# Two-batch transformer block: group norm, rotary biased attention, GELU feed-forward

A Trainium2 kernel in raw Bass, and a series of changes to it. Each change is traced through the code, then its result is given.

The kernel takes two batches of 512 tokens of width 192 through a group norm, a layer norm, a rotary attention with 12 heads and a position bias, a residual, a second layer norm and a GELU feed-forward layer. `schedule()` lays all work out as steps in `HEAD`, slots and `TAIL`; the tensor, GPSIMD and sync blocks walk `STEPS`, while the scalar and vector blocks walk `order(...)`, which moves some steps back by a slot or two. Matrix products go to eight PSUM banks, and the factors of several are split into a high and a low part to keep precision. Every handover between engines, and every reuse of a bank or an SBUF buffer, is ordered by explicit semaphores that count up. A `filled` semaphore per bank announces finished products, and named counts such as `exp_ok`, `attn_ok` and `n3l_ok` announce what the other engines have read or written.

## The inputs

The reference program's inputs, by name, type and shape:

~~~text
x: float32 [2, 16, 32, 192]
L0_conv_wq: float32 [192, 192]
L0_conv_bq: float32 [192]
L0_conv_wk: float32 [192, 192]
L0_conv_bk: float32 [192]
L0_conv_wv: float32 [192, 192]
L0_conv_bv: float32 [192]
L0_conv_wo: float32 [192, 192]
L0_conv_bo: float32 [192]
L0_conv_attn_biases: float32 [12, 2]
L0_conv_ln1_g: float32 [192]
L0_conv_ln1_b: float32 [192]
L0_conv_ln3_g: float32 [192]
L0_conv_ln3_b: float32 [192]
L0_conv_w1: float32 [192, 768]
L0_conv_b1: float32 [768]
L0_conv_w2: float32 [768, 192]
L0_conv_b2: float32 [192]
~~~

## The kernel

This version passes the check below. Parts that the changes do not touch are left out, as marked.

~~~python
import concourse.bass as bass
from concourse import mybir
from contextlib import ExitStack
fp32 = mybir.dt.float32
fp32r = mybir.dt.float32r
int32 = mybir.dt.int32
ALU = mybir.AluOpType
ACT = mybir.ActivationFunctionType
AX = mybir.AxisListType
P = 128
B, C, S, D = 2, 16, 32, 192
T = C * S
NT = T // P
NH, HD = 12, 16
F = 768
NF = F // P
GROUPS, GW = 32, D // 32
GJ = 4
NG = NH // GJ
EPS = 1e-5
KA, KB = P, D - P
DQK = 2 * D
ROW_BIAS, ROW_MAX, ROWS = 64, 98, 100
VW = 32
COL = {}
_at = 0
for _name, _n in (("ident", P), ("cos", NT * 4), ("sin", NT * 4), ("nsin", NT * 4), ("g1", 2), ("c1", 2), ("g3", 2), ("c3", 2), ("b1", NF), ("qscale", 1), ("low", 1), ("ca", 1), ("cb", 1), ("ab0", NH), ("ab1", NH)):
    COL[_name] = (_at, _at + _n)
    _at += _n
NSMALL = _at
NW = 3 * D + D + F
NWS = 3 * D + F
NROW = 3 * D + D + D
NPROB = 12
PER = GJ * NT
EXP_LAG = 24
WORK_BANKS, EXP_BANKS, MAX_BANKS = (0, 1), (2, 3, 4), (5, 6, 7)
def schedule():
    head = [("sum", 0, 0), ("gn", 0, 0), ("centre", 0, 0), ("sum", 0, 1), ("gn", 0, 1), ("var", 0, 0), ("scale", 0, 0)]
    head += [("stats1", 0, t) for t in range(NT)] + [("wbias", 0, 0), ("wsplit", 0, 0), ("wbias", 0, 2)]
    head += [("z1", 0, t) for t in range(NT)] + [("norm1", 0, c) for c in range(2)]
    head += [("sum", 1, 0), ("low1", 0, 0), ("low1", 0, 1), ("wbias", 0, 1), ("gn", 1, 0), ("centre", 1, 0)]
    head += [("proj", 0, 0), ("proj", 0, 1), ("sum", 1, 1), ("proj", 0, 2), ("proj", 0, 3), ("gn", 1, 1)]
    head += [("tr_qk", 0, 0), ("tr_qk", 0, 1), ("var", 1, 0), ("tr_qk", 0, 2)]
    head += [("stack", 0, i) for i in range(4)]
    slots = {}
    def put(k, *steps):
        slots.setdefault(k, []).extend(steps)
    units = NH * NT
    for k in range(B * units):
        b, u = divmod(k, units)
        put(k, ("max", b, u))
        if u % PER == PER - 1:
            put(k, ("split", b, u // PER))
            put(k + 2, ("maxrow", b, u // PER))
        put(EXP_LAG + k, ("exp", b, u))
        if u % GJ == GJ - 1:
            put(EXP_LAG + k + 2, *(("pv", b, u - GJ + 1 + j) for j in range(GJ)))
        if u % PER == PER - 1 and k < B * units - 1:
            put(EXP_LAG + k + 5, ("tr_o", b, u // PER))
    fill = [(1, ("stack", 0, 4)), (2, ("stack", 0, 5)), (3, ("stack", 0, 6)), (4, ("stack", 0, 7)),
            (3, ("proj", 0, NT)), (6, ("proj", 0, NT + 1)), (14, ("wsplit", 0, 1)), (0, ("scale", 1, 0)),
            (16, ("norm1", 1, 0)), (17, ("norm1", 1, 1)), (16, ("low1", 1, 0)), (17, ("low1", 1, 1)),
            (36, ("proj", 1, NT)), (39, ("proj", 1, NT + 1))]
    fill += [(7 + t, ("stats1", 1, t)) for t in range(NT)] + [(12 + t, ("z1", 1, t)) for t in range(NT)]
    fill += [(19 + 2 * n, ("proj", 1, n)) for n in range(NT)] + [(29 + 2 * n, ("tr_qk", 1, n)) for n in range(NG)]
    done = EXP_LAG + units
    fill += [(done + 16, ("tr_attn", 0, 0)), (done + 18, ("tr_attn", 0, 1)), (done + 21, ("out", 0, 0)),
             (done + 24, ("out", 0, 1)), (done + 38, ("norm3", 0, 0)), (done + 39, ("low3", 0, 0)),
             (done + 40, ("norm3", 0, 1)), (done + 41, ("low3", 0, 1))]
    fill += [(done + 26 + t, ("stats3", 0, t)) for t in range(NT)] + [(done + 32 + t, ("z3", 0, t)) for t in range(NT)]
    for k, step in fill:
        put(k, step)
    middle = sorted(((k, step) for k in slots for step in slots[k]), key=lambda at: at[0])
    up0, up1 = ([("up", b, n) for n in range(NF)] for b in range(B))
    tail = (up0[:2] + [("tr_o", B - 1, NG - 1)] + up0[2:3] + [("tr_attn", 1, c) for c in range(2)] + up0[3:5]
            + [("out", 1, n) for n in range(2)] + up0[5:] + [("stats3", 1, t) for t in range(NT)]
            + [("z3", 1, t) for t in range(NT)] + [("down", 0, n) for n in range(2)]
            + [("norm3", 1, 0), ("norm3", 1, 1), ("low3", 1, 0), ("low3", 1, 1)] + up1 + [("down", 1, n) for n in range(2)])
    return head, middle, tail
HEAD, SLOTS, TAIL = schedule()
MIDDLE = [step for _, step in SLOTS]
STEPS = HEAD + MIDDLE + TAIL
GROUP_LIST = [(b, g) for b in range(B) for g in range(NG)]
FILLING = ("wbias", "gn", "norm1", "norm3", "proj", "tr_qk", "stack", "maxrow", "pv", "tr_o", "tr_attn", "out", "up", "down")
def banks():
# ... lines 87 to 89 left out
    for at, step in enumerate(STEPS):
        kind, b, i = step
        if step == MIDDLE[0]:
            free = WORK_BANKS + EXP_BANKS
            given |= {k: last.get(k) for k in MAX_BANKS}
        elif step == ("exp", 0, 0):
            free = WORK_BANKS[1:]
            given |= {k: last.get(k) for k in EXP_BANKS}
        elif at == after_max + 1:
            free = free + MAX_BANKS
        elif step == TAIL[0]:
            free = tuple(range(8))
        if kind not in FILLING:
            continue
        if kind == "pv" and i % PER:
            for table in (bank, turn):
                table[step] = table[(kind, b, i - 1)]
# ... lines 107 to 119 left out
BANK, TURN, BEFORE, GIVEN, AFTER_MAX = banks()
LATER = {"act": {"norm1": 1, "tr_qk": 1, "maxrow": 1, "pv": 1, "tr_attn": 1, "norm3": 1, "stack": 1},
         "dve": {"proj": 1, "tr_qk": 2, "low1": 2, "low3": 2, "tr_o": 2, "out": 2}}
SLOT_OF = {step: k for k, step in SLOTS}
NEXT = {before: step for step, before in BEFORE.items()}
def order(engine):
    def at(slot_step):
        slot, step = slot_step
        product = (step[0].replace("low", "norm"), *step[1:])
        limit = SLOT_OF.get(NEXT.get(product), slot + 9)
        return max(slot, min(slot + LATER[engine].get(step[0], 0), limit))
    return HEAD + [step for _, step in sorted(SLOTS, key=at)] + TAIL
LOAD_AFTER = {}
# ... lines 133 to 137 left out
NTH = {}
# ... lines 139 to 143 left out
def build(nc, x, small, wa, wb, w2, rows, keyrows, out):
    ctx = ExitStack()
    with ctx:
        def sb(name, shape, dt=fp32):
            return ctx.enter_context(nc.sbuf_tensor(name, shape, dt))
        def sem(name):
            return ctx.enter_context(nc.semaphore(name))
# ... lines 151 to 197 left out
        ps = [ctx.enter_context(nc.psum_tensor(f"bank{i}", [P, T], fp32))[:, :] for i in range(8)]
        scr = nc.dram_tensor("qk_scratch", (B, NG, 2 * GJ, 3 * HD, T), fp32, kind="Internal").ap()
# ... lines 200 to 261 left out
        def wait_read(eng, step):
            kind, b, n = step
            if kind == "gn":
                eng.wait_ge((centred, vars_ok)[n], b + 1)
            else:
                eng.wait_ge(read[kind], NTH[step])
        def wait_filled(eng, step):
            eng.wait_ge(filled[BANK[step]], TURN[step])
        def col(name, rows_=slice(None)):
            return small_sb[rows_, COL[name][0]:COL[name][1]]
        def view(ap, *dims):
            return bass.AP(tensor=ap.tensor, offset=ap.offset, ap=[list(ap.ap[0]), *[list(d) for d in dims]])
        def work(step):
            return ps[BANK[step]]
        WRITES = 48
        ROPES = ([(0, 1), (0, 3)], [(0, 0), (0, 2)] + [(1, t) for t in range(NT)])
# ... lines 278 to 295 left out
        def wait_stacks(eng, b, h):
            if b == 0 and h < GJ:
                eng.wait_ge(stacked, 2 * (h + 1))
            else:
                eng.wait_ge(st_ok[h], 32 * (b + (h >= GJ)))
        def wait_pv(eng, i):
            g, u = divmod(i, PER)
            if u == PER - 1:
                wait_filled(eng, ("pv", g // NG, PER * (g % NG) + u))
            else:
                eng.wait_ge(pv_used, (PER - 1) * g + u + 1)
        PIECES = ((0, 3 * D, 0, col("g1")), (4 * D, 4 * D + F, 3 * D, col("g3")))
        def weights_low(eng, which):
            lo, hi, at, gain = PIECES[which]
            for w, high, dst, c in ((wa_sb, wa_h, wa_l, 0), (wb_sb, wb_h, wb_l, 1)):
                eng.wait_ge(wh_ok[which], c + 1)
                eng.scalar_tensor_tensor(out=dst[:, at:at + hi - lo], in0=w[:, lo:hi], scalar=gain[:, c:c + 1],
                                         in1=high[:, at:at + hi - lo].bitcast(fp32),
                                         op0=ALU.mult, op1=ALU.subtract).then_inc(wl_ok[which], 1)
        def scale(eng, b):
            eng.wait_ge(squared, b + 1)
            yv = view(y_sb[:, b], [D, NT], [GW, GROUPS], [1, GW])
            eng.tensor_tensor(yv, yv, view(stat_g[:, 1, :], [0, NT], [1, GROUPS], [0, GW]), ALU.mult)\
               .then_inc(gn_ok, 1)
        @block.sync
        def _(sp):
# ... lines 322 to 329 left out
            sp.dma_start(keyrows_sb[ROW_BIAS:ROWS, :], keyrows).then_inc(key_in, 16)
            sp.dma_start(w2_sb[:], w2).then_inc(w2_in, 16)
            sp.wait_ge(key_in, 16)
            sp.dma_start(k_st[ROW_BIAS:ROWS, :, :].bitcast(fp32),
                         view(keyrows_sb[ROW_BIAS:ROWS, :], [0, NH], [1, T])).then_inc(st_const, 16)
            def load_head(b, h):
                sp.wait_ge(scr_ok[h // GJ], WRITES * (b + (h >= GJ)))
                if b:
                    sp.wait_ge(exp_ok, PER * (h // GJ) + PER - GJ + h % GJ + 1)
                for st, at, step_, start in ((q_st, h % GJ, 0, 1), (k_st, GJ + h % GJ, 1, 0)):
                    src = scr[b, h // GJ, at, HD * start:HD * (start + 1), :]
                    src = bass.AP(tensor=src.tensor, offset=src.offset, ap=[[step_ * HD * T, 2], [T, 2 * HD], [1, T]])
                    sp.dma_start(st[0:ROW_BIAS, h, :].bitcast(fp32), src).then_inc(st_ok[h], 16)
            for step in STEPS:
                kind, b, n = step
                if kind == "tr_qk" and (b or n):
                    for src, ok, row, first in ((qk_h, h_ok, 1, 0), (qk_l, l_ok, 2, 0), (qk_l, l_ok, 0, GJ)):
                        sp.wait_ge(ok, NG * b + n + 1)
                        sp.dma_start(scr[b, n, first:, HD * row:HD * (row + 1), :],
                                     src[HD * first:P, n, :].bitcast(fp32)).then_inc(scr_ok[n], 16)
                for lb, lh in LOAD_AFTER.get(step, []):
                    load_head(lb, lh)
                if kind == "maxrow":
                    sp.wait_ge(mrow_ok, NG * b + n + 1)
                    for part in range(2):
                        dst = q_st[ROW_MAX + part:ROW_MAX + part + 1, GJ * n:GJ * (n + 1), :].bitcast(fp32)
                        sp.dma_start(dst, maxrow[GJ * part:GJ * (part + 1), :].bitcast(fp32)).then_inc(st_max[n], 16)
                if kind == "down":
                    sp.wait_ge(out_ok, 2 * b + n + 1)
# ... lines 359 to 361 left out
        def _(pool):
# ... lines 363 to 368 left out
            for part in range(2):
                pool.memset(sel[part][:].bitcast(fp32), 0.0).then_inc(sel_ok, 1)
            pool.wait_ge(sel_ok, 2)
            pool.wait_ge(small_in, 16)
            for part, k, first, apart, times in ((0, 0, 0, 2, 2), (1, 0, 1, 2, 2), (0, 1, 1, 1, 2), (1, 1, 0, 3, 2)):
                dst = view(sel[part][:, 64 * k + HD * first:], [2 * 64, GJ], [HD * apart, times], [1, HD])
                src = view(col("ident")[:, GJ * HD * k:], [HD, GJ], [0, times], [1, HD])
                pool.tensor_copy(dst, src).then_inc(sel_ok, 1)
            def rsqrt(dst, var, n):
                v = pool_v[:, 0:n]
                pool.tensor_scalar(v, var, EPS, None, ALU.add).then_inc(pool_v_ok, 1)
                pool.wait_ge(pool_v_ok, rstds + 1)
                pool.tensor_tensor(dst, v, half[:, 0:n], ALU.pow).then_inc(rstd_ok, 1)
                pool.wait_ge(rstd_ok, rstds + 1)
            for step in STEPS:
                kind, b, n = step
                if step == ("var", 1, 0):
                    pool.wait_ge(vars_ok, b + 1)
                    rsqrt(stat_g[:, 1, :], stat_g[:, 0, :], GROUPS)
                    rstds += 1
                if step == ("scale", 1, 0):
                    scale(pool, b)
                if step == ("wsplit", 0, 1):
                    lo, hi, at, gain = PIECES[1]
                    pool.wait_ge(wbias_ok, 3)
                    for c, (w, high, dst) in enumerate(((wa_sb, wa_h, wa_l), (wb_sb, wb_h, wb_l))):
                        pool.wait_ge(wh_ok[1], c + 1)
                        pool.tensor_scalar(w[:, lo:hi], w[:, lo:hi], gain[:, c:c + 1], None, ALU.mult)\
                            .then_inc(w_scaled, 1)
                        pool.wait_ge(w_scaled, c + 1)
                        pool.tensor_tensor(dst[:, at:at + hi - lo], w[:, lo:hi], high[:, at:at + hi - lo].bitcast(fp32),
                                           ALU.subtract).then_inc(wl_ok[1], 1)
                if kind == "proj" and (b, n) in ROPES[1]:
                    rope(pool, 1, b, n)
                if kind in ("stats1", "stats3") and n == NT - 1:
                    pool.wait_ge(stats_ok, b + 1 + (B if kind == "stats3" else 0))
                    rsqrt(rstd[:], mv[:, :, 1], NT)
                    rstds += 1
                if step in (("norm1", 1, 1), ("tr_qk", 1, NG - 1)):
                    b = int(kind == "tr_qk")
                    pool.wait_ge(centred, b + 1)
                    b2r = view(rows_sb[:, NROW - D:NROW], [0, NT], [1, D])
                    pool.tensor_tensor(x_sb[:, b], x_sb[:, b], b2r, ALU.add).then_inc(xb2_ok, 1)
                    pool.wait_ge(z_ok, NT * (b + 1))
                    bor = view(rows_sb[:, 3 * D:4 * D], [0, NT], [1, D])
                    pool.tensor_tensor(y_sb[:, b], y_sb[:, b], bor, ALU.add).then_inc(ybo_ok, 1)
                if kind == "z3" and n == 0:
                    pool.wait_ge(flat_ok, 2 * b + 2)
                    pool.wait_ge(xb2_ok, b + 1)
                    pool.tensor_tensor(x_sb[:, b], flat, x_sb[:, b], ALU.add).then_inc(res_ok, 1)
        @block.scalar
        def _(act):
            act.dma_start(small_sb[:], small).then_inc(small_in, 16)
            def weights_high(which):
                act.wait_ge(small_in, 16)
                lo, hi, at, gain = PIECES[which]
                for w, dst, c in ((wa_sb, wa_h, 0), (wb_sb, wb_h, 1)):
                    act.activation(dst[:, at:at + hi - lo], w[:, lo:hi], ACT.Copy, scale=gain[:, c:c + 1])\
                       .then_inc(wh_ok[which], 1)
            act.wait_ge(const_ok, 1)
            act.activation(sq[:, 0:1], mean_w[:, 0:1], ACT.Sqrt).then_inc(std_ok, 1)
            exps = 0
            for step in order("act"):
# ... lines 432 to 437 left out
                if step == ("var", 0, 0):
# ... lines 439 to 442 left out
                    weights_high(0)
                bias_heads = range(GJ) if step == ("wbias", 0, 2) else range(GJ + 2 * n, GJ + 2 * n + 2) if kind == "proj" and b == 0 and n < NT else ()
                if bias_heads:
                    act.wait_ge(coef_ok, 1)
                    act.wait_ge(key_in, 16)
                    for h in bias_heads:
                        act.activation(q_st[ROW_BIAS:ROW_MAX, h, :], keyrows_sb[ROW_BIAS:ROW_MAX, :], ACT.Copy,
                                       scale=coef[ROW_BIAS:ROW_MAX, 3, h:h + 1]).then_inc(st_bias, 1)
                if step == ("wsplit", 0, 1):
                    weights_high(1)
                if kind in ("norm1", "norm3"):
                    wait_filled(act, step)
                    if b:
                        wait_filled(act, ("proj", 0, NT + 1) if kind == "norm1" else ("up", 0, NF - 1))
                    elif kind == "norm3":
                        wait_filled(act, ("stack", 0, 2 * GJ - 1))
                    m, dst = ((KA, (n1, n3)[kind == "norm3"][0]), (KB, (n1, n3)[kind == "norm3"][2]))[n]
                    act.activation(dst[0:m, :], work(step)[0:m, :], ACT.Copy)\
                       .then_inc(n1h_ok if kind == "norm1" else n3h_ok, 1)
                if kind == "tr_qk":
                    wait_filled(act, step)
                    if b and n:
                        act.wait_ge(scr_ok[n], WRITES)
                    elif b:
                        wait_filled(act, ("stack", 0, 2 * GJ - 1))
                    act.activation(qk_h[:, n, :], work(step), ACT.Copy, scale=col("qscale")).then_inc(h_ok, 1)
                if kind == "stack":
                    wait_filled(act, step)
                    act.activation((q_st, k_st)[n % 2][0:ROW_BIAS, n // 2, :], work(step)[0:ROW_BIAS, :], ACT.Copy)\
                       .then_inc(stacked, 1)
                if kind == "maxrow":
                    wait_filled(act, step)
                    if NTH[step] > 1:
                        pb, pg = GROUP_LIST[NTH[step] - 2]
                        act.wait_ge(st_max[pg], 32 * (pb + 1))
                    act.activation(maxrow[:], work(step)[0:2 * GJ, :], ACT.Copy).then_inc(mrow_ok, 1)
                if kind == "exp":
                    if exps >= NPROB:
                        wait_pv(act, exps - NPROB)
                    act.wait_ge(exp_filled, exps + 1)
                    act.activation(probs[:, exps % NPROB, :], ps[EXP_BANKS[exps % len(EXP_BANKS)]], ACT.Exp).then_inc(exp_ok, 1)
                    exps += 1
                if kind == "pv" and n % PER == PER - 1:
                    wait_filled(act, step)
                    if NTH[step] > 1:
                        wait_filled(act, ("tr_o", *GROUP_LIST[NTH[step] - 2]))
                    act.wait_ge(st_const, 16)
                    act.activation(o_sb[:], work(step), ACT.Copy).then_inc(o_ok, 1)
                if kind == "tr_attn":
                    wait_filled(act, step)
                    if b:
                        wait_filled(act, ("out", 0, 1))
                    m, dst = ((KA, at_a), (KB, at_b))[n]
                    act.wait_ge(wl_ok[0], 2)
                    act.wait_ge(wbias_ok, 2)
                    act.activation(dst, work(step)[0:m, :], ACT.Copy).then_inc(at_ok, 1)
                if kind == "up":
                    wait_filled(act, step)
                    act.wait_ge(wbias_ok, 3)
                    act.activation(hid_sb[:, b, n, :], work(step), ACT.Gelu, bias=b1_sb[:, n:n + 1]).then_inc(hid_ok, 1)
        @block.tensor
        def _(pe):
            ident = col("ident")
            def turn(step, src, m, ok=None, count=0):
                for t in range(NT):
                    if ok is rope_ok:
                        pe.wait_ge(rope_ok[t], count + 1)
                    elif ok is not None:
                        pe.wait_ge(ok, count + t + 1)
                    mm = pe.transpose(work(step)[0:m, P * t:P * (t + 1)], src(t), ident)
                return mm
            def contract(dst, left, right):
                pairs = ((0, 0), (0, 1), (1, 0), (2, 2), (2, 3))
                for k, (i, j) in enumerate(pairs):
                    mm = pe.matmul(dst, left(i), right(j), start=(k == 0), stop=(k == len(pairs) - 1))
                return mm
            def weights(lo, hi):
                return lambda j: (wa_h, wa_l, wb_h, wb_l)[j][:, lo:hi]
            def tile(t):
                return slice(P * t, P * (t + 1))
            pe.wait_ge(const_ok, 1)
            maxs = exps = 0
            for step in STEPS:
                kind, b, n = step
                if kind in FILLING:
                    if BEFORE.get(step):
                        wait_read(pe, BEFORE[step])
                    if step in AFTER_MAX and BANK[step] in EXP_BANKS + MAX_BANKS:
                        pe.wait_ge(exp_ok if BANK[step] in EXP_BANKS else max_ok, NT * NH * B)
                    w = work(step)
                if kind == "wbias":
                    pe.wait_ge(small_in, 16)
                    pe.wait_ge(w_in, 48)
                    parts = ((0, wa_sb, KA), (1, wb_sb, KB))
                    lo, hi = ((0, DQK), (DQK, 3 * D), (0, 0))[n]
                    for c, wt, m in parts if n < 2 else ():
                        mm = pe.matmul(w[:, 0:hi - lo], view(col("c1", slice(0, m))[:, c:c + 1], [0, P]),
                                       wt[0:m, lo:hi], start=(c == 0), stop=(c == 1))
                    for j in range(NF if n == 2 else 0):
                        for c, wt, m in parts:
                            mm = pe.matmul(w[:, j:j + 1], wt[0:m, 4 * D + P * j:4 * D + P * (j + 1)],
                                           col("c3", slice(0, m))[:, c:c + 1], start=(c == 0), stop=(c == 1))
                if kind == "gn":
                    pe.wait_ge(summed, 2 * b + n + 1)
                    mm = pe.matmul(w[:, 0:GROUPS], mean_w[:], sums[:], start=True, stop=True)
                if kind in ("norm1", "norm3"):
                    if n == 0:
                        pe.wait_ge(small_in, 16)
                    lo, hi = ((0, KA), (KA, D))[n]
                    mm = turn(step, lambda t: z_sb[:, t, lo:hi], hi - lo, z_ok, NT * (b + (B if kind == "norm3" else 0)))
                if kind == "proj":
                    pe.wait_ge(n1h_ok, 2 * b + 2)
                    pe.wait_ge(n1l_ok, 2 * b + 2)
                    pe.wait_ge(wh_ok[0], 2)
                    pe.wait_ge(wl_ok[0], 2)
                    if n < NT:
                        mm = contract(w[:, 0:DQK], lambda i: n1[i][:, tile(n)], weights(0, DQK))
                    else:
                        for k in range(2):
                            mm = contract(w[:, D * k:D * (k + 1)], lambda i: n1[i][:, tile(2 * (n - NT) + k)],
                                          weights(DQK, 3 * D))
                if kind == "stack":
                    pe.wait_ge(sel_ok, 6)
                    pe.wait_ge(l_ok, 1)
                    for part, src in enumerate((qk_h, qk_l)):
                        mm = pe.matmul(w[0:ROW_BIAS, :], sel[part][:, 64 * n:64 * (n + 1)], src[:, 0, :],
                                       start=(part == 0), stop=(part == 1))
                if kind == "tr_qk":
                    mm = turn(step, lambda t: view(qk_sb[:, t, 2 * GJ * n, :], [1, P]), P, rope_ok, b)
                if kind == "maxrow":
                    pe.wait_ge(split_ok, NTH[step])
                    mm = turn(step, lambda t: negmax_p[:, t].rearrange("p a j -> p (a j)"), 2 * GJ)
                if kind == "max":
                    h, t = divmod(n, NT)
                    wait_stacks(pe, b, h)
                    pe.wait_ge(st_const, 16)
                    pe.wait_ge(st_bias, h + 1)
                    bank = MAX_BANKS[maxs % len(MAX_BANKS)]
                    if maxs >= len(MAX_BANKS):
                        pe.wait_ge(max_ok, maxs + 1 - len(MAX_BANKS))
                    elif GIVEN[bank]:
                        wait_read(pe, GIVEN[bank])
                    pe.matmul(ps[bank], q_st[0:ROW_MAX, h, tile(t)], k_st[0:ROW_MAX, h, :],
                              start=True, stop=True).then_inc(max_filled, 1)
                    maxs += 1
                if kind == "exp":
                    t, h = n % PER // GJ, n // PER * GJ + n % GJ
                    pe.wait_ge(st_max[h // GJ], 32 * (b + 1))
                    bank = EXP_BANKS[exps % len(EXP_BANKS)]
                    if exps >= len(EXP_BANKS):
                        pe.wait_ge(exp_ok, exps + 1 - len(EXP_BANKS))
                    elif GIVEN[bank]:
                        wait_read(pe, GIVEN[bank])
                    pe.matmul(ps[bank], k_st[0:ROWS, h, tile(t)], q_st[0:ROWS, h, :],
                              start=True, stop=True).then_inc(exp_filled, 1)
                    exps += 1
                if kind == "pv":
                    t, j = divmod(n % PER, GJ)
                    i = NH * NT * b + n
                    if n % PER == 0:
                        pe.wait_ge(proj_ok, (NT + 2) * (b + 1))
                    pe.wait_ge(exp_ok, i + 1)
                    mm = pe.matmul(w[VW * j:VW * (j + 1), :], v_sb[:, b, t, n // PER * GJ + j, :], probs[:, i % NPROB, :],
                                   start=(t == 0), stop=(t == NT - 1), tile_position=(0, VW * j))
                if kind == "tr_o":
                    pe.wait_ge(o_ok, NTH[step])
                    mm = turn(step, lambda t: o_sb[:, tile(t)], P)
                if kind == "tr_attn":
                    pe.wait_ge(attn_ok, NG * (b + 1))
                    lo, hi = ((0, KA), (KA, D))[n]
                    mm = turn(step, lambda t: attn[:, t, lo:hi], hi - lo)
                if kind == "out":
                    pe.wait_ge(at_ok, 2 * (b + 1))
                    for k in range(2):
                        pe.matmul(w[:, D * k:D * (k + 1)], at_a[:, tile(2 * n + k)], wa_sb[:, 3 * D:4 * D],
                                  start=True, stop=False)
                        mm = pe.matmul(w[:, D * k:D * (k + 1)], at_b[:, tile(2 * n + k)], wb_sb[0:KB, 3 * D:4 * D],
                                       start=False, stop=True)
                if kind == "up":
                    pe.wait_ge(n3h_ok, 2 * (b + 1))
                    pe.wait_ge(n3l_ok, 2 * (b + 1))
                    pe.wait_ge(wh_ok[1], 2)
                    pe.wait_ge(wl_ok[1], 2)
                    lo = 3 * D + P * n
                    pairs = ((0, 0), (1, 0), (0, 1), (2, 2), (3, 2))
                    for k, (i, j) in enumerate(pairs):
                        mm = pe.matmul(w, weights(lo, lo + P)(i), n3[j][:], start=(k == 0), stop=(k == len(pairs) - 1))
                if kind == "down":
                    pe.wait_ge(w2_in, 16)
                    pe.wait_ge(hid_ok, NF * (b + 1))
                    for k in range(2):
                        for f in range(NF):
                            mm = pe.matmul(w[:, D * k:D * (k + 1)], hid_sb[:, b, f, tile(2 * n + k)], w2_sb[:, f, :],
                                           start=(f == 0), stop=(f == NF - 1))
                if kind == "pv" and n % PER < PER - 1:
                    mm.then_inc(pv_used, 1)
                elif kind in FILLING:
                    mm.then_inc(filled[BANK[step]], 1)
        @block.vector
        def _(dve):
            links = [0]
            def link(ins):
                links[0] += 1
                ins.then_inc(dve_chain, 1)
                dve.wait_ge(dve_chain, links[0])
            def sum_groups(src, count):
                dve.wait_ge(*count)
                dve.tensor_reduce(sums[:], view(src, [GW, GROUPS], [D, NT], [1, GW]), AX.XY, ALU.add).then_inc(summed, 1)
            def stats(src, t):
                dve.bn_stats(stat[:, t, :], src[:, t, :]).then_inc(dve_chain, 1)
                links[0] += 1
                if t == NT - 1:
                    dve.wait_ge(dve_chain, links[0])
                    for k in range(NT):
                        dve.bn_aggr(mv[:, k, :], stat[:, k, :])\
                           .then_inc(*((stats_ok, 1) if k == NT - 1 else (dve_chain, 1)))
                    links[0] += NT - 1
            def normed(src, t, count):
                dve.wait_ge(rstd_ok, count)
                dve.tensor_scalar(z_sb[:, t, :], src[:, t, :], mv[:, t, 0:1], rstd[:, t:t + 1],
                                  ALU.subtract, ALU.mult).then_inc(z_ok, 1)
            def coefficients():
                dve.wait_ge(small_in, 16)
                r = slice(ROW_BIAS, ROW_MAX)
                link(dve.tensor_scalar(coef[r, 0, :], col("ab0", r), col("ca", r), None, ALU.mult))
                link(dve.scalar_tensor_tensor(out=coef[r, 1, :], in0=col("ab1", r), scalar=col("cb", r),
                                              in1=coef[r, 0, :], op0=ALU.mult, op1=ALU.add))
                link(dve.tensor_copy(coef[r, 2, :].bitcast(fp32r), coef[r, 1, :]))
                link(dve.tensor_scalar(coef[r, 0, :], coef[r, 2, :], col("low", r), None, ALU.mult))
                dve.tensor_tensor(coef[r, 3, :], coef[r, 1, :], coef[r, 0, :], ALU.subtract).then_inc(coef_ok, 1)
            maxs = 0
            for step in order("dve"):
# ... lines 675 to 713 left out
                if kind == "wbias" and n == 2:
                    wait_filled(dve, step)
                    dve.tensor_tensor(b1_sb[:], col("b1"), work(step)[:, 0:NF], ALU.add).then_inc(wbias_ok, 1)
                if kind == "wbias" and n == 1:
                    wait_filled(dve, step)
# ... lines 719 to 722 left out
                if kind in ("low1", "low3"):
                    full = work((kind.replace("low", "norm"), b, n))
                    dve.wait_ge(n1h_ok if kind == "low1" else n3h_ok, 2 * b + n + 1)
                    dst = n1 if kind == "low1" else n3
                    if n == 0:
                        ins = dve.tensor_tensor(dst[1][:], full, dst[0][:].bitcast(fp32), ALU.subtract)
                    else:
                        ins = dve.tensor_tensor(dst[2][KB:P, :], full[0:KB, :], dst[2][0:KB, :].bitcast(fp32),
                                                ALU.subtract)
                    ins.then_inc(n1l_ok if kind == "low1" else n3l_ok, 1)
                if kind == "z1":
                    if b:
                        wait_filled(dve, ("norm1", 0, 1))
                    normed(y_sb[:, b], n, 1 + 2 * b)
                if kind == "stats3":
                    dve.wait_ge(flat_ok, 2 * b + 2)
                    stats(flat, n)
                if kind == "z3":
                    wait_filled(dve, ("norm1", 1, 1) if b == 0 else ("norm3", 0, 1))
                    normed(flat, n, 4 + b)
                if kind == "proj":
                    wait_filled(dve, step)
                    dve.wait_ge(wbias_ok, 1)
                    if n < NT:
                        if b:
                            wait_filled(dve, ("tr_qk", b - 1, 2))
                        dve.tensor_tensor(qk_sb[:, n].rearrange("p h d -> p (h d)"), work(step)[:, 0:DQK],
                                          rows_sb[:, 0:DQK], ALU.add).then_inc(proj_ok, 1)
                        if (b, n) in ROPES[0]:
                            rope(dve, 0, b, n)
                    else:
# ... lines 754 to 756 left out
                        dve.tensor_tensor(v_sb[:, b, t:t + 2, :, 0:HD], view(work(step), [D, 2], [HD, NH], [1, HD]),
                                          view(rows_sb[:, DQK:3 * D], [0, 2], [HD, NH], [1, HD]), ALU.add)\
                           .then_inc(proj_ok, 1)
                if kind == "tr_qk":
                    dve.wait_ge(h_ok, NG * b + n + 1)
                    if b and n:
                        dve.wait_ge(scr_ok[n], WRITES)
                    elif b:
                        wait_filled(dve, ("stack", 0, 2 * GJ - 1))
                    dve.scalar_tensor_tensor(out=qk_l[:, n, :], in0=work(step), scalar=col("qscale"),
                                             in1=qk_h[:, n, :].bitcast(fp32), op0=ALU.mult, op1=ALU.subtract)\
                       .then_inc(l_ok, 1)
                if kind == "max":
                    h, t = divmod(n, NT)
                    if n % (GJ * NT) == 0 and maxs:
                        dve.wait_ge(split_ok, NG * b + h // GJ)
                    maxs += 1
                    dve.wait_ge(max_filled, maxs)
                    dve.tensor_reduce(negmax[:, t, h % GJ:h % GJ + 1], ps[MAX_BANKS[(maxs - 1) % len(MAX_BANKS)]], AX.X, ALU.max,
                                      negate=True).then_inc(max_ok, 1)
                if kind == "split":
                    dve.wait_ge(max_ok, maxs)
                    if NTH[step] > 1:
                        wait_filled(dve, ("maxrow", *GROUP_LIST[NTH[step] - 2]))
                    link(dve.tensor_copy(negmax_p[:, :, 0, :].bitcast(fp32r), negmax[:]))
                    dve.tensor_tensor(negmax_p[:, :, 1, :], negmax[:], negmax_p[:, :, 0, :], ALU.subtract)\
                       .then_inc(split_ok, 1)
                if kind == "tr_o":
                    wait_filled(dve, step)
                    if n == 0:
                        wait_filled(dve, ("tr_attn", 0, 1) if b else ("tr_qk", 1, NG - 1))
                    link(dve.reciprocal(rec[:], view(work(step)[:, HD:HD + 1], [P, NT], [VW, GJ])))
                    dve.tensor_tensor(view(attn[:, :, 64 * n:64 * (n + 1)], [D, NT], [HD, GJ], [1, HD]),
                                      view(work(step), [P, NT], [VW, GJ], [1, HD]),
                                      view(rec[:], [GJ, NT], [1, GJ], [0, HD]), ALU.mult).then_inc(attn_ok, 1)
                if kind == "out":
                    wait_filled(dve, step)
                    dve.wait_ge(ybo_ok, b + 1)
                    if b and n == 0:
                        dve.wait_ge(res_ok, b)
                    dve.tensor_tensor(flat[:, 2 * n:2 * n + 2, :], view(work(step), [D, 2], [1, D]),
                                      y_sb[:, b, 2 * n:2 * n + 2, :], ALU.add).then_inc(flat_ok, 1)
                if kind == "down":
                    wait_filled(dve, step)
# ... lines 801 to 805 left out
def kernel(**inputs):
# ... lines 807 to 811 left out
    def chunks(v):
        a = np.zeros((P, 2), f)
        a[:, 0] = v[:KA]
        a[:, 1] = np.tile(v[KA:], 2)
        return a
# ... lines 817 to 829 left out
    def turns(q, k):
        both = np.stack([a.reshape(-1, NG, GJ * HD) for a in (q, k)], axis=2)
        return both.reshape(*q.shape[:-1], 2 * D)
# ... lines 833 to 842 left out
    args = [nc.dram_tensor(k, v.shape, fp32, kind="ExternalInput").ap() for k, v in arrays.items()]
    out = nc.dram_tensor("out_0", (B, C, S, D), fp32, kind="ExternalOutput").ap()
# ... lines 845 to 847 left out
~~~

## The check

Each version is built for the chip and then run in the instruction-level simulator with its race detector on. The run must end, and the outputs must be finite and agree with the reference within bounds. A version can fail by a data race (a PSUM bank conflict among them), a semaphore race, a deadlock, NaN or inf, wrong values, a read of memory that it has not written, or a refusal by the build. The simulator fills memory that was never written with NaN and refuses most reads of bytes that still belong to an earlier tile.

## Change 1, to the kernel above

~~~diff
--- before.py
+++ after.py
@@ -562,8 +562,9 @@
                             mm = contract(w[:, D * k:D * (k + 1)], lambda i: n1[i][:, tile(2 * (n - NT) + k)],
                                           weights(DQK, 3 * D))
                 if kind == "stack":
-                    pe.wait_ge(sel_ok, 6)
-                    pe.wait_ge(l_ok, 1)
+                    if n == 0:
+                        pe.wait_ge(sel_ok, 6)
+                        pe.wait_ge(l_ok, 1)
                     for part, src in enumerate((qk_h, qk_l)):
                         mm = pe.matmul(w[0:ROW_BIAS, :], sel[part][:, 64 * n:64 * (n + 1)], src[:, 0, :],
                                        start=(part == 0), stop=(part == 1))
~~~

The change makes the tensor engine wait on `sel_ok` and `l_ok` only at the `stack` step with `n == 0`, where it previously waited at every `stack` step. Two things are to be checked: whether `("stack", 0, 0)` precedes every other `stack` step in the tensor engine's order, and whether those two counts cover all that later steps read from `sel`, `qk_h` and `qk_l`.

`HEAD` ends with `[("stack", 0, i) for i in range(4)]`, and `fill` puts the other four `stack` steps at slots 1 to 4. The tensor block runs `for step in STEPS`, so `("stack", 0, 0)` is the first of eight, all of batch 0. Its two waits stand in that engine's stream ahead of the seven later steps, and both semaphores only count up.

`sel_ok` is raised by two memsets and by four passes of `pool.tensor_copy(dst, src)`, so 6 stands for every one of these writes to both `sel` tensors, whichever 64 columns a step takes. Of `qk_h` and `qk_l` the products read only `src[:, 0, :]`. `l_ok` reaches 1 when the vector engine has written `qk_l[:, 0, :]` at `("tr_qk", 0, 0)`, and it wrote that after `dve.wait_ge(h_ok, NG * b + n + 1)`, here 1, so `qk_h[:, 0, :]` is finished too.

Group 0 is rewritten at `("tr_qk", 1, 0)`, where the scalar and vector engines both wait for `("stack", 0, 2 * GJ - 1)`, the eighth step. What the first wait proved stays true for all eight.

Verdict: it passes the check.

Result: the version passed the check.

## Change 2, on top of change 1

~~~diff
--- before.py
+++ after.py
@@ -522,6 +522,7 @@
                 return slice(P * t, P * (t + 1))
             pe.wait_ge(const_ok, 1)
             maxs = exps = 0
+            taken_back = []
             for step in STEPS:
                 kind, b, n = step
                 if kind in FILLING:
@@ -575,9 +576,12 @@
                     mm = turn(step, lambda t: negmax_p[:, t].rearrange("p a j -> p (a j)"), 2 * GJ)
                 if kind == "max":
                     h, t = divmod(n, NT)
-                    wait_stacks(pe, b, h)
-                    pe.wait_ge(st_const, 16)
-                    pe.wait_ge(st_bias, h + 1)
+                    if t == 0:
+                        wait_stacks(pe, b, h)
+                        if b == 0:
+                            pe.wait_ge(st_bias, h + 1)
+                        if maxs == 0:
+                            pe.wait_ge(st_const, 16)
                     bank = MAX_BANKS[maxs % len(MAX_BANKS)]
                     if maxs >= len(MAX_BANKS):
                         pe.wait_ge(max_ok, maxs + 1 - len(MAX_BANKS))
@@ -588,7 +592,8 @@
                     maxs += 1
                 if kind == "exp":
                     t, h = n % PER // GJ, n // PER * GJ + n % GJ
-                    pe.wait_ge(st_max[h // GJ], 32 * (b + 1))
+                    if n % PER == 0:
+                        pe.wait_ge(st_max[h // GJ], 32 * (b + 1))
                     bank = EXP_BANKS[exps % len(EXP_BANKS)]
                     if exps >= len(EXP_BANKS):
                         pe.wait_ge(exp_ok, exps + 1 - len(EXP_BANKS))
@@ -602,35 +607,38 @@
                     i = NH * NT * b + n
                     if n % PER == 0:
                         pe.wait_ge(proj_ok, (NT + 2) * (b + 1))
-                    pe.wait_ge(exp_ok, i + 1)
+                    if j == 0:
+                        pe.wait_ge(exp_ok, i + GJ)
                     mm = pe.matmul(w[VW * j:VW * (j + 1), :], v_sb[:, b, t, n // PER * GJ + j, :], probs[:, i % NPROB, :],
                                    start=(t == 0), stop=(t == NT - 1), tile_position=(0, VW * j))
                 if kind == "tr_o":
                     pe.wait_ge(o_ok, NTH[step])
                     mm = turn(step, lambda t: o_sb[:, tile(t)], P)
                 if kind == "tr_attn":
-                    pe.wait_ge(attn_ok, NG * (b + 1))
+                    if n == 0:
+                        pe.wait_ge(attn_ok, NG * (b + 1))
                     lo, hi = ((0, KA), (KA, D))[n]
                     mm = turn(step, lambda t: attn[:, t, lo:hi], hi - lo)
                 if kind == "out":
-                    pe.wait_ge(at_ok, 2 * (b + 1))
+                    if n == 0:
+                        pe.wait_ge(at_ok, 2 * (b + 1))
                     for k in range(2):
                         pe.matmul(w[:, D * k:D * (k + 1)], at_a[:, tile(2 * n + k)], wa_sb[:, 3 * D:4 * D],
                                   start=True, stop=False)
                         mm = pe.matmul(w[:, D * k:D * (k + 1)], at_b[:, tile(2 * n + k)], wb_sb[0:KB, 3 * D:4 * D],
                                        start=False, stop=True)
                 if kind == "up":
-                    pe.wait_ge(n3h_ok, 2 * (b + 1))
-                    pe.wait_ge(n3l_ok, 2 * (b + 1))
-                    pe.wait_ge(wh_ok[1], 2)
-                    pe.wait_ge(wl_ok[1], 2)
+                    if n == 0:
+                        pe.wait_ge(n3l_ok, 2 * (b + 1))
+                        pe.wait_ge(wl_ok[1], 2)
                     lo = 3 * D + P * n
                     pairs = ((0, 0), (1, 0), (0, 1), (2, 2), (3, 2))
                     for k, (i, j) in enumerate(pairs):
                         mm = pe.matmul(w, weights(lo, lo + P)(i), n3[j][:], start=(k == 0), stop=(k == len(pairs) - 1))
                 if kind == "down":
-                    pe.wait_ge(w2_in, 16)
-                    pe.wait_ge(hid_ok, NF * (b + 1))
+                    if n == 0:
+                        pe.wait_ge(w2_in, 16)
+                        pe.wait_ge(hid_ok, NF * (b + 1))
                     for k in range(2):
                         for f in range(NF):
                             mm = pe.matmul(w[:, D * k:D * (k + 1)], hid_sb[:, b, f, tile(2 * n + k)], w2_sb[:, f, :],
~~~

The change moves many tensor-engine waits to the first step of each run, drops the `n3h_ok` and `wh_ok[1]` waits in `up`, and waits once per four `pv` products. Two things are to be checked: whether `n3l_ok` and `wl_ok[1]` imply the dropped counts, and whether `exp_ok` can reach `i + GJ` before any of those four products has released its `probs` slot.

`low3` on the vector engine waits for `n3h_ok` at `2 * b + n + 1` before it raises `n3l_ok`. `n3l_ok` at `2 * (b + 1)` therefore contains `n3h_ok` at the same count. For the weights, `pool.wait_ge(wh_ok[1], c + 1)` precedes each subtraction that raises `wl_ok[1]`, so 2 there contains 2 of `wh_ok[1]`. `up` runs from `n == 0` in each batch, and `n3` is rewritten only after `("up", 0, NF - 1)`.

The four products `i` to `i + 3` need exponentials through index `i + 3`. That one reuses a slot of 12, so `wait_pv` asks for product `i - 9`, which is earlier on the tensor engine. Its score product sits in slot `EXP_LAG + k` and the four `pv` steps in `EXP_LAG + k + 2`, so `i + GJ` is reachable with none of the four slots released.

The other moved waits stand at the first step of each run: `t == 0` of a head, `n % PER == 0` of a group, `n == 0` of a batch. Their counts do not depend on the steps that follow, and the bias rows are written in batch 0 only.

Verdict: it passes the check.

Result: the version passed the check.

## Change 3, on top of change 2

~~~diff
--- before.py
+++ after.py
@@ -528,7 +528,8 @@
                 if kind in FILLING:
                     if BEFORE.get(step):
                         wait_read(pe, BEFORE[step])
-                    if step in AFTER_MAX and BANK[step] in EXP_BANKS + MAX_BANKS:
+                    if step in AFTER_MAX and BANK[step] in EXP_BANKS + MAX_BANKS and not BANK[step] in taken_back:
+                        taken_back.append(BANK[step])
                         pe.wait_ge(exp_ok if BANK[step] in EXP_BANKS else max_ok, NT * NH * B)
                     w = work(step)
                 if kind == "wbias":
@@ -552,10 +553,9 @@
                     lo, hi = ((0, KA), (KA, D))[n]
                     mm = turn(step, lambda t: z_sb[:, t, lo:hi], hi - lo, z_ok, NT * (b + (B if kind == "norm3" else 0)))
                 if kind == "proj":
-                    pe.wait_ge(n1h_ok, 2 * b + 2)
-                    pe.wait_ge(n1l_ok, 2 * b + 2)
-                    pe.wait_ge(wh_ok[0], 2)
-                    pe.wait_ge(wl_ok[0], 2)
+                    if n == 0:
+                        pe.wait_ge(n1l_ok, 2 * b + 2)
+                        pe.wait_ge(wl_ok[0], 2)
                     if n < NT:
                         mm = contract(w[:, 0:DQK], lambda i: n1[i][:, tile(n)], weights(0, DQK))
                     else:
@@ -563,9 +563,8 @@
                             mm = contract(w[:, D * k:D * (k + 1)], lambda i: n1[i][:, tile(2 * (n - NT) + k)],
                                           weights(DQK, 3 * D))
                 if kind == "stack":
-                    if n == 0:
-                        pe.wait_ge(sel_ok, 6)
-                        pe.wait_ge(l_ok, 1)
+                    pe.wait_ge(sel_ok, 6)
+                    pe.wait_ge(l_ok, 1)
                     for part, src in enumerate((qk_h, qk_l)):
                         mm = pe.matmul(w[0:ROW_BIAS, :], sel[part][:, 64 * n:64 * (n + 1)], src[:, 0, :],
                                        start=(part == 0), stop=(part == 1))
@@ -576,12 +575,9 @@
                     mm = turn(step, lambda t: negmax_p[:, t].rearrange("p a j -> p (a j)"), 2 * GJ)
                 if kind == "max":
                     h, t = divmod(n, NT)
-                    if t == 0:
-                        wait_stacks(pe, b, h)
-                        if b == 0:
-                            pe.wait_ge(st_bias, h + 1)
-                        if maxs == 0:
-                            pe.wait_ge(st_const, 16)
+                    wait_stacks(pe, b, h)
+                    pe.wait_ge(st_const, 16)
+                    pe.wait_ge(st_bias, h + 1)
                     bank = MAX_BANKS[maxs % len(MAX_BANKS)]
                     if maxs >= len(MAX_BANKS):
                         pe.wait_ge(max_ok, maxs + 1 - len(MAX_BANKS))
~~~

The change waits once per reclaimed bank through `taken_back`, reduces the `proj` waits to `n1l_ok` and `wl_ok[0]` at `n == 0`, and restores the per-step waits in `stack` and `max`. Two things are to be checked: whether one wait per bank covers every later `AFTER_MAX` step, and whether `n1l_ok` and `wl_ok[0]` imply the dropped `n1h_ok` and `wh_ok[0]` counts.

`NT * NH * B` is 4 × 12 × 2 = 96, the total number of exponentials and equally of maxima, so `exp_ok` and `max_ok` never pass it. `free` takes in `MAX_BANKS` after the last maximum and the exponential banks at `TAIL[0]`. The first `AFTER_MAX` step on a bank waits for 96 and enters the bank in `taken_back`; the engine runs in program order, so later users of that bank follow the same wait. Between two such users `wait_read(pe, BEFORE[step])` still runs wherever a step has a `BEFORE` entry.

`low1` waits for `n1h_ok` at `2 * b + n + 1` before it raises `n1l_ok`; at `2 * b + 2` both high parts are written. `weights_low` does `eng.wait_ge(wh_ok[which], c + 1)` before each increment of `wl_ok[which]`, so 2 contains both high weights. `("proj", 0, 0)` is in `HEAD` and `("proj", 1, 0)` at slot 19, each first of its batch, and batch 1 overwrites `n1` only after `("proj", 0, NT + 1)`.

The restored waits in `stack` and `max` ask for counts that earlier steps already reach: 6, 1, 16, at most 12 for `st_bias`, and in `wait_stacks` the count that `t == 0` already asked for.

Verdict: it passes the check.

Result: the version passed the check.

## Change 4, on top of change 2

~~~diff
--- before.py
+++ after.py
@@ -55,20 +55,20 @@
             put(k + 2, ("maxrow", b, u // PER))
         put(EXP_LAG + k, ("exp", b, u))
         if u % GJ == GJ - 1:
-            put(EXP_LAG + k + 2, *(("pv", b, u - GJ + 1 + j) for j in range(GJ)))
+            put(EXP_LAG + k + 3, *(("pv", b, u - GJ + 1 + j) for j in range(GJ)))
         if u % PER == PER - 1 and k < B * units - 1:
-            put(EXP_LAG + k + 5, ("tr_o", b, u // PER))
+            put(EXP_LAG + k + 8, ("tr_o", b, u // PER))
     fill = [(1, ("stack", 0, 4)), (2, ("stack", 0, 5)), (3, ("stack", 0, 6)), (4, ("stack", 0, 7)),
-            (3, ("proj", 0, NT)), (6, ("proj", 0, NT + 1)), (14, ("wsplit", 0, 1)), (0, ("scale", 1, 0)),
+            (3, ("proj", 0, NT)), (6, ("proj", 0, NT + 1)), (60, ("wsplit", 0, 1)), (0, ("scale", 1, 0)),
             (16, ("norm1", 1, 0)), (17, ("norm1", 1, 1)), (16, ("low1", 1, 0)), (17, ("low1", 1, 1)),
             (36, ("proj", 1, NT)), (39, ("proj", 1, NT + 1))]
     fill += [(7 + t, ("stats1", 1, t)) for t in range(NT)] + [(12 + t, ("z1", 1, t)) for t in range(NT)]
     fill += [(19 + 2 * n, ("proj", 1, n)) for n in range(NT)] + [(29 + 2 * n, ("tr_qk", 1, n)) for n in range(NG)]
     done = EXP_LAG + units
-    fill += [(done + 16, ("tr_attn", 0, 0)), (done + 18, ("tr_attn", 0, 1)), (done + 21, ("out", 0, 0)),
-             (done + 24, ("out", 0, 1)), (done + 38, ("norm3", 0, 0)), (done + 39, ("low3", 0, 0)),
-             (done + 40, ("norm3", 0, 1)), (done + 41, ("low3", 0, 1))]
-    fill += [(done + 26 + t, ("stats3", 0, t)) for t in range(NT)] + [(done + 32 + t, ("z3", 0, t)) for t in range(NT)]
+    fill += [(done + 10, ("tr_attn", 0, 0)), (done + 11, ("tr_attn", 0, 1)), (done + 14, ("out", 0, 0)),
+             (done + 17, ("out", 0, 1)), (done + 33, ("norm3", 0, 0)), (done + 33, ("low3", 0, 0)),
+             (done + 34, ("norm3", 0, 1)), (done + 34, ("low3", 0, 1)), (50, ("residual", 0, 0)), (55, ("residual", 1, 0))]
+    fill += [(done + 20 + t, ("stats3", 0, t)) for t in range(NT)] + [(done + 27 + t, ("z3", 0, t)) for t in range(NT)]
     for k, step in fill:
         put(k, step)
     middle = sorted(((k, step) for k in slots for step in slots[k]), key=lambda at: at[0])
@@ -404,8 +404,7 @@
                     pool.wait_ge(stats_ok, b + 1 + (B if kind == "stats3" else 0))
                     rsqrt(rstd[:], mv[:, :, 1], NT)
                     rstds += 1
-                if step in (("norm1", 1, 1), ("tr_qk", 1, NG - 1)):
-                    b = int(kind == "tr_qk")
+                if kind == "residual":
                     pool.wait_ge(centred, b + 1)
                     b2r = view(rows_sb[:, NROW - D:NROW], [0, NT], [1, D])
                     pool.tensor_tensor(x_sb[:, b], x_sb[:, b], b2r, ALU.add).then_inc(xb2_ok, 1)
@@ -528,7 +527,8 @@
                 if kind in FILLING:
                     if BEFORE.get(step):
                         wait_read(pe, BEFORE[step])
-                    if step in AFTER_MAX and BANK[step] in EXP_BANKS + MAX_BANKS:
+                    if step in AFTER_MAX and BANK[step] in EXP_BANKS + MAX_BANKS and not BANK[step] in taken_back:
+                        taken_back.append(BANK[step])
                         pe.wait_ge(exp_ok if BANK[step] in EXP_BANKS else max_ok, NT * NH * B)
                     w = work(step)
                 if kind == "wbias":
@@ -552,10 +552,9 @@
                     lo, hi = ((0, KA), (KA, D))[n]
                     mm = turn(step, lambda t: z_sb[:, t, lo:hi], hi - lo, z_ok, NT * (b + (B if kind == "norm3" else 0)))
                 if kind == "proj":
-                    pe.wait_ge(n1h_ok, 2 * b + 2)
-                    pe.wait_ge(n1l_ok, 2 * b + 2)
-                    pe.wait_ge(wh_ok[0], 2)
-                    pe.wait_ge(wl_ok[0], 2)
+                    if n == 0:
+                        pe.wait_ge(n1l_ok, 2 * b + 2)
+                        pe.wait_ge(wl_ok[0], 2)
                     if n < NT:
                         mm = contract(w[:, 0:DQK], lambda i: n1[i][:, tile(n)], weights(0, DQK))
                     else:
@@ -636,11 +635,11 @@
                     for k, (i, j) in enumerate(pairs):
                         mm = pe.matmul(w, weights(lo, lo + P)(i), n3[j][:], start=(k == 0), stop=(k == len(pairs) - 1))
                 if kind == "down":
-                    if n == 0:
-                        pe.wait_ge(w2_in, 16)
-                        pe.wait_ge(hid_ok, NF * (b + 1))
+                    pe.wait_ge(w2_in, 16)
                     for k in range(2):
                         for f in range(NF):
+                            if n == 0 and k == 0:
+                                pe.wait_ge(hid_ok, NF * b + f + 1)
                             mm = pe.matmul(w[:, D * k:D * (k + 1)], hid_sb[:, b, f, tile(2 * n + k)], w2_sb[:, f, :],
                                            start=(f == 0), stop=(f == NF - 1))
                 if kind == "pv" and n % PER < PER - 1:
@@ -794,6 +793,8 @@
                     wait_filled(dve, step)
                     if n == 0:
                         wait_filled(dve, ("tr_attn", 0, 1) if b else ("tr_qk", 1, NG - 1))
+                    if NTH[step] > 1:
+                        dve.wait_ge(attn_ok, NTH[step] - 1)
                     link(dve.reciprocal(rec[:], view(work(step)[:, HD:HD + 1], [P, NT], [VW, GJ])))
                     dve.tensor_tensor(view(attn[:, :, 64 * n:64 * (n + 1)], [D, NT], [HD, GJ], [1, HD]),
                                       view(work(step), [P, NT], [VW, GJ], [1, HD]),
~~~

The change shifts many schedule slots, adds `residual` steps, thins the `proj` and bank waits, splits the `hid_ok` wait in `down`, and adds an `attn_ok` wait to `tr_o`. Two things are to be checked: whether each `reciprocal` into `rec` follows the previous group's last read of it, and whether every wait in the moved steps can be met in each engine's new order.

The multiply that reads `rec` raises `attn_ok` once per group, six times in all. `NTH[step]` is the ordinal that `GROUP_LIST[NTH[step] - 2]` uses to name the group before. The sixth `tr_o`, in `TAIL`, therefore waits for 5, which the fifth multiply supplies, and only then does `dve.reciprocal(rec[:], ...)` write. The slots of `tr_o` lie 16 apart and `order("dve")` moves them by at most 2, so each wait looks back to an instruction already issued on the same engine.

For `pv`, exponential `i + 3` needs product `i - 9`, and its score product lies three slots ahead, so `exp_ok` at `i + GJ` is reached. With `done` = 72, the last `tr_o` of batch 0 lies at slot 79, at most 81 on the vector engine, before `tr_attn` at 82 asks for `attn_ok` 3. `residual` at 50 and 55 needs `z_ok` 4 and 8, from `z1` no later than slot 15, and precedes `out` at 86. `wsplit` at 60 precedes `up` in `TAIL`.

In `down` the six waits on `hid_ok` during the first pass end at `NF * (b + 1)`, which covers the other passes. One wait for 96 per reclaimed bank is the final count, and `n1l_ok` and `wl_ok[0]` contain their high counts.

Verdict: it passes the check.

Result: the version passed the check.

## Change 5, on top of change 2

~~~diff
--- before.py
+++ after.py
@@ -528,7 +528,8 @@
                 if kind in FILLING:
                     if BEFORE.get(step):
                         wait_read(pe, BEFORE[step])
-                    if step in AFTER_MAX and BANK[step] in EXP_BANKS + MAX_BANKS:
+                    if step in AFTER_MAX and BANK[step] in EXP_BANKS + MAX_BANKS and not BANK[step] in taken_back:
+                        taken_back.append(BANK[step])
                         pe.wait_ge(exp_ok if BANK[step] in EXP_BANKS else max_ok, NT * NH * B)
                     w = work(step)
                 if kind == "wbias":
@@ -607,8 +608,7 @@
                     i = NH * NT * b + n
                     if n % PER == 0:
                         pe.wait_ge(proj_ok, (NT + 2) * (b + 1))
-                    if j == 0:
-                        pe.wait_ge(exp_ok, i + GJ)
+                    pe.wait_ge(exp_ok, i + 1)
                     mm = pe.matmul(w[VW * j:VW * (j + 1), :], v_sb[:, b, t, n // PER * GJ + j, :], probs[:, i % NPROB, :],
                                    start=(t == 0), stop=(t == NT - 1), tile_position=(0, VW * j))
                 if kind == "tr_o":
~~~

The change waits once per reclaimed bank by recording it in `taken_back`, and makes each `pv` product wait for `exp_ok` at `i + 1` instead of once per four products. Two things are to be checked: whether the first wait on a bank covers all later `AFTER_MAX` steps using it, and whether `i + 1` guarantees that the `probs` slot each product reads is written.

96 is `NT * NH * B`, the number of exponentials and of maxima over both batches, so the wait in the `AFTER_MAX` line asks for a final count. A bank enters `taken_back` together with that wait, and the tensor block walks `STEPS` in order. Any later step on the bank stands behind it in the same stream, while `wait_read(pe, BEFORE[step])` continues to order one such user after the previous one's reader.

Product `i` = `NH * NT * b + n` reads `probs[:, i % NPROB, :]`. The scalar engine writes `probs[:, exps % NPROB, :]` with `exps` counting from 0 over the same 96 units, since `exp` and `pv` derive the same head and tile from `n`, and raises `exp_ok` by one each time. `exp` has no entry in `LATER`, so its order is that of the slots. The Trainium skill's PSUM page calls the scalar queue strict FIFO and says that an update on an engine instruction fires at its completion. `exp_ok` at `i + 1` therefore includes the write of index `i`.

The slot is overwritten by exponential `i + 12`, which first passes `wait_pv(act, exps - NPROB)`, that is product `i`. Each product reads its own data.

Verdict: it passes the check.

Result: the version passed the check.

## Change 6, to the kernel above

~~~diff
--- before.py
+++ after.py
@@ -551,10 +551,9 @@
                     lo, hi = ((0, KA), (KA, D))[n]
                     mm = turn(step, lambda t: z_sb[:, t, lo:hi], hi - lo, z_ok, NT * (b + (B if kind == "norm3" else 0)))
                 if kind == "proj":
-                    pe.wait_ge(n1h_ok, 2 * b + 2)
-                    pe.wait_ge(n1l_ok, 2 * b + 2)
-                    pe.wait_ge(wh_ok[0], 2)
-                    pe.wait_ge(wl_ok[0], 2)
+                    if n == 0:
+                        pe.wait_ge(n1l_ok, 2 * b + 2)
+                        pe.wait_ge(wl_ok[0], 2)
                     if n < NT:
                         mm = contract(w[:, 0:DQK], lambda i: n1[i][:, tile(n)], weights(0, DQK))
                     else:
~~~

The change removes the `n1h_ok` and `wh_ok[0]` waits from `proj` and keeps those on `n1l_ok` and `wl_ok[0]` only at `n == 0`. Two things are to be checked: whether the two remaining counts imply that every high part in `n1`, `wa_h` and `wb_h` is written, and whether `("proj", b, 0)` precedes each batch's other `proj` steps on the tensor engine.

On the vector engine `low1` does `dve.wait_ge(n1h_ok if kind == "low1" else n3h_ok, 2 * b + n + 1)` and then raises `n1l_ok`. Two such steps per batch bring `n1l_ok` to `2 * b + 2`, and the second of them has seen `n1h_ok` at that same count. `weights_low` waits for `wh_ok[which]` at `c + 1` ahead of each of its two increments of `wl_ok[which]`, so `wl_ok[0]` at 2 contains `wh_ok[0]` at 2. The high parts in `n1`, `wa_h` and `wb_h` are thus finished whenever the low ones are.

`("proj", 0, 0)` stands in `HEAD` before `("proj", 0, 1)` to `("proj", 0, 3)`, and the two value steps of batch 0 follow at slots 3 and 6. In batch 1, `19 + 2 * n` puts step 0 at slot 19, the others at 21 to 25, and the value steps at 36 and 39. The tensor engine takes `STEPS` in this order.

Between the steps of one batch nothing replaces `n1`: batch 1 writes its high parts only after `wait_filled` on `("proj", 0, NT + 1)`, and its low parts follow those.

Verdict: it passes the check.

Result: the version passed the check.

## Change 7, on top of change 2

~~~diff
--- before.py
+++ after.py
@@ -55,20 +55,20 @@
             put(k + 2, ("maxrow", b, u // PER))
         put(EXP_LAG + k, ("exp", b, u))
         if u % GJ == GJ - 1:
-            put(EXP_LAG + k + 2, *(("pv", b, u - GJ + 1 + j) for j in range(GJ)))
+            put(EXP_LAG + k + 3, *(("pv", b, u - GJ + 1 + j) for j in range(GJ)))
         if u % PER == PER - 1 and k < B * units - 1:
-            put(EXP_LAG + k + 5, ("tr_o", b, u // PER))
+            put(EXP_LAG + k + 8, ("tr_o", b, u // PER))
     fill = [(1, ("stack", 0, 4)), (2, ("stack", 0, 5)), (3, ("stack", 0, 6)), (4, ("stack", 0, 7)),
-            (3, ("proj", 0, NT)), (6, ("proj", 0, NT + 1)), (14, ("wsplit", 0, 1)), (0, ("scale", 1, 0)),
+            (3, ("proj", 0, NT)), (6, ("proj", 0, NT + 1)), (60, ("wsplit", 0, 1)), (0, ("scale", 1, 0)),
             (16, ("norm1", 1, 0)), (17, ("norm1", 1, 1)), (16, ("low1", 1, 0)), (17, ("low1", 1, 1)),
             (36, ("proj", 1, NT)), (39, ("proj", 1, NT + 1))]
     fill += [(7 + t, ("stats1", 1, t)) for t in range(NT)] + [(12 + t, ("z1", 1, t)) for t in range(NT)]
     fill += [(19 + 2 * n, ("proj", 1, n)) for n in range(NT)] + [(29 + 2 * n, ("tr_qk", 1, n)) for n in range(NG)]
     done = EXP_LAG + units
-    fill += [(done + 16, ("tr_attn", 0, 0)), (done + 18, ("tr_attn", 0, 1)), (done + 21, ("out", 0, 0)),
-             (done + 24, ("out", 0, 1)), (done + 38, ("norm3", 0, 0)), (done + 39, ("low3", 0, 0)),
-             (done + 40, ("norm3", 0, 1)), (done + 41, ("low3", 0, 1))]
-    fill += [(done + 26 + t, ("stats3", 0, t)) for t in range(NT)] + [(done + 32 + t, ("z3", 0, t)) for t in range(NT)]
+    fill += [(done + 10, ("tr_attn", 0, 0)), (done + 11, ("tr_attn", 0, 1)), (done + 14, ("out", 0, 0)),
+             (done + 17, ("out", 0, 1)), (done + 33, ("norm3", 0, 0)), (done + 33, ("low3", 0, 0)),
+             (done + 34, ("norm3", 0, 1)), (done + 34, ("low3", 0, 1)), (50, ("residual", 0, 0)), (55, ("residual", 1, 0))]
+    fill += [(done + 20 + t, ("stats3", 0, t)) for t in range(NT)] + [(done + 27 + t, ("z3", 0, t)) for t in range(NT)]
     for k, step in fill:
         put(k, step)
     middle = sorted(((k, step) for k in slots for step in slots[k]), key=lambda at: at[0])
@@ -404,8 +404,7 @@
                     pool.wait_ge(stats_ok, b + 1 + (B if kind == "stats3" else 0))
                     rsqrt(rstd[:], mv[:, :, 1], NT)
                     rstds += 1
-                if step in (("norm1", 1, 1), ("tr_qk", 1, NG - 1)):
-                    b = int(kind == "tr_qk")
+                if kind == "residual":
                     pool.wait_ge(centred, b + 1)
                     b2r = view(rows_sb[:, NROW - D:NROW], [0, NT], [1, D])
                     pool.tensor_tensor(x_sb[:, b], x_sb[:, b], b2r, ALU.add).then_inc(xb2_ok, 1)
@@ -528,7 +527,8 @@
                 if kind in FILLING:
                     if BEFORE.get(step):
                         wait_read(pe, BEFORE[step])
-                    if step in AFTER_MAX and BANK[step] in EXP_BANKS + MAX_BANKS:
+                    if step in AFTER_MAX and BANK[step] in EXP_BANKS + MAX_BANKS and not BANK[step] in taken_back:
+                        taken_back.append(BANK[step])
                         pe.wait_ge(exp_ok if BANK[step] in EXP_BANKS else max_ok, NT * NH * B)
                     w = work(step)
                 if kind == "wbias":
@@ -552,10 +552,9 @@
                     lo, hi = ((0, KA), (KA, D))[n]
                     mm = turn(step, lambda t: z_sb[:, t, lo:hi], hi - lo, z_ok, NT * (b + (B if kind == "norm3" else 0)))
                 if kind == "proj":
-                    pe.wait_ge(n1h_ok, 2 * b + 2)
-                    pe.wait_ge(n1l_ok, 2 * b + 2)
-                    pe.wait_ge(wh_ok[0], 2)
-                    pe.wait_ge(wl_ok[0], 2)
+                    if n == 0:
+                        pe.wait_ge(n1l_ok, 2 * b + 2)
+                        pe.wait_ge(wl_ok[0], 2)
                     if n < NT:
                         mm = contract(w[:, 0:DQK], lambda i: n1[i][:, tile(n)], weights(0, DQK))
                     else:
@@ -636,11 +635,11 @@
                     for k, (i, j) in enumerate(pairs):
                         mm = pe.matmul(w, weights(lo, lo + P)(i), n3[j][:], start=(k == 0), stop=(k == len(pairs) - 1))
                 if kind == "down":
-                    if n == 0:
-                        pe.wait_ge(w2_in, 16)
-                        pe.wait_ge(hid_ok, NF * (b + 1))
+                    pe.wait_ge(w2_in, 16)
                     for k in range(2):
                         for f in range(NF):
+                            if n == 0 and k == 0:
+                                pe.wait_ge(hid_ok, NF * b + f + 1)
                             mm = pe.matmul(w[:, D * k:D * (k + 1)], hid_sb[:, b, f, tile(2 * n + k)], w2_sb[:, f, :],
                                            start=(f == 0), stop=(f == NF - 1))
                 if kind == "pv" and n % PER < PER - 1:
~~~

The change shifts `pv`, `tr_o`, `wsplit` and later slots, gives the residual additions their own `residual` steps, thins the `proj` and bank waits, and splits the `hid_ok` wait in `down`. Two things are to be checked: whether the `residual` steps finish before `out` and `z3` use `y_sb` and `x_sb`, and whether each `reciprocal` into `rec` follows the previous group's last read of it.

The `residual` steps sit at slots 50 and 55. They wait for `centred`, and for `z_ok` at 4 and 8, which `z1` supplies by slot 15. They raise `xb2_ok` and `ybo_ok`; `out` waits for `ybo_ok` at `b + 1`, and the addition at `z3` for `xb2_ok` at `b + 1`. That place holds.

`rec` is one buffer. The multiply that reads it raises only `attn_ok`, while `link` waits just for the reciprocal before it. Group (1, 1) ends at `k` = 79, so its `tr_o` lies at slot 24 + 79 + 8 = 111. The last maximum and split are at 95, and `("low3", 0, 1)` is at `done + 34` = 106, at most 108 on the vector engine. Nothing else follows there until `tr_o` of group (1, 2) in `TAIL`.

That reciprocal waits for its product. The tensor engine before it has waited for `o_ok`, and at `("up", 0, 0)` for `n3l_ok` 2, raised before the multiply; it asks for `attn_ok` 6 only later, at `("tr_attn", 1, 0)`. With eight banks free, neither the product nor the two `up` steps before it need reuse the previous group's bank. No semaphore puts the write of `rec` after the multiply's read.

Verdict: it fails with a data race.

Result: the version failed with a data race.

~~~text
RaceCondition: Single-core race (core 0)
WRITE(rec) without proper synchronization with prior op READ(rec) which is DVE instruction #211, but this WRITE is only synchronized with DVE instructions through #210.
Prior Instruction I-2337 : DVE TensorTensor wait:S[dve_chain]>=40 out=[dt.float32@qk_sb_set+64:[[1536, 128], [192, 4], [1, 64]]] in=[dt.float32@bank5_set:[[512, 128], [32, 16], [1, 16]], dt.float32@rec_set:[[16, 128], [1, 16], [0, 16]]] op=AluOpType.mult  update:S[attn_ok]++1
Current Instruction I-2339 : DVE Reciprocal wait:S[filled0]>=18 out=[dt.float32@rec_set:[[16, 128], [1, 16]]] in=[dt.float32@bank0_set+16:[[512, 128], [32, 16]]]  update:S[dve_chain]++1
~~~
